# A change to a kernel

A Trainium2 kernel in raw Bass. Each change is traced through the code before it is run; then its result is given, and at the end why.

## The inputs

From the reference program:

~~~python
kernel_name = 'mk_vit_tower_cls_d2_tok_img768_r4_31c7b2'
~~~

The reference program's inputs, by name, type and shape:

~~~text
x: float32 [32, 3, 128, 128]
cls_tok: float32 [1, 1, 192]
L0_tok_a1_n1g: float32 [147]
L0_tok_a1_n1b: float32 [147]
L0_tok_a1_kqvw: float32 [147, 192]
L0_tok_a1_kqvb: float32 [192]
L0_tok_a1_projw: float32 [64, 64]
L0_tok_a1_projb: float32 [64]
L0_tok_a1_n2g: float32 [64]
L0_tok_a1_n2b: float32 [64]
L0_tok_a1_w1: float32 [64, 64]
L0_tok_a1_b1: float32 [64]
L0_tok_a1_w2: float32 [64, 64]
L0_tok_a1_b2: float32 [64]
L0_tok_a1_w: float32 [32, 64]
L0_tok_a2_n1g: float32 [576]
L0_tok_a2_n1b: float32 [576]
L0_tok_a2_kqvw: float32 [576, 192]
L0_tok_a2_kqvb: float32 [192]
L0_tok_a2_projw: float32 [64, 64]
L0_tok_a2_projb: float32 [64]
L0_tok_a2_n2g: float32 [64]
L0_tok_a2_n2b: float32 [64]
L0_tok_a2_w1: float32 [64, 64]
L0_tok_a2_b1: float32 [64]
L0_tok_a2_w2: float32 [64, 64]
L0_tok_a2_b2: float32 [64]
L0_tok_a2_w: float32 [32, 64]
L0_tok_proj_w: float32 [576, 192]
L0_tok_proj_b: float32 [192]
L0_attn_QW_w: float32 [192, 192]
L0_attn_QW_b: float32 [192]
L0_attn_KW_w: float32 [192, 192]
L0_attn_KW_b: float32 [192]
L0_attn_VW_w: float32 [192, 192]
L0_attn_VW_b: float32 [192]
L0_attn_OW_w: float32 [192, 192]
L0_attn_OW_b: float32 [192]
L0_ffn_ln1_g: float32 [192]
L0_ffn_ln1_b: float32 [192]
L0_ffn_qkv_w: float32 [576, 192]
L0_ffn_proj_w: float32 [192, 192]
L0_ffn_proj_b: float32 [192]
L0_ffn_ln2_g: float32 [192]
L0_ffn_ln2_b: float32 [192]
L0_ffn_gate_w: float32 [8, 192]
L0_ffn_gate_b: float32 [8]
L0_ffn_w1: float32 [8, 768, 192]
L0_ffn_b1: float32 [8, 768]
L0_ffn_w2: float32 [8, 192, 768]
L0_ffn_b2: float32 [8, 192]
L1_attn_A_w1: float32 [192, 384]
L1_attn_A_b1: float32 [384]
L1_attn_A_w2: float32 [384, 16]
L1_attn_A_b2: float32 [16]
L1_attn_B_w1: float32 [192, 384]
L1_attn_B_b1: float32 [384]
L1_attn_B_w2: float32 [384, 16]
L1_attn_B_b2: float32 [16]
L1_attn_C_w1: float32 [192, 384]
L1_attn_C_b1: float32 [384]
L1_attn_C_w2: float32 [384, 16]
L1_attn_C_b2: float32 [16]
L1_attn_d_w1: float32 [192, 192]
L1_attn_d_b1: float32 [192]
L1_attn_d_w2: float32 [192, 192]
L1_attn_d_b2: float32 [192]
L1_attn_D_param: float32 [192]
L1_attn_log_dt: float32 [192]
L1_ffn_Wg: float32 [8, 192]
L1_ffn_bg: float32 [8]
L1_ffn_W1: float32 [8, 469, 192]
L1_ffn_W2: float32 [8, 469, 192]
L1_ffn_W3: float32 [8, 192, 469]
~~~

## The kernel

This version passes the check below. Parts that the changes do not touch are left out, as marked.

~~~python
from contextlib import ExitStack
import concourse.bass as bass
from concourse import mybir
from concourse.alu_op_type import AluOpType as ALU
ACT = mybir.ActivationFunctionType
F32 = mybir.dt.float32
I32, U32 = mybir.dt.int32, mybir.dt.uint32
AX_X = mybir.AxisListType.X
PARTS = 128
BANK = 512
IMAGES, CHANNELS, SIDE = 32, 3, 128
EMB, FEATS = 64, 32
EPS = 1e-5
def dram(ap, offset, dims):
    return bass.AP(ap.tensor, offset, [list(d) for d in dims])
# ... lines 16 to 18 left out
def wait(eng, sem, n):
    if not isinstance(n, int) or n > 0:
        eng.wait_ge(sem, n)
class Stage:
    def __init__(self, nc, ctx, name):
        self.nc, self.ctx, self.name = nc, ctx, name
    def sbuf(self, name, shape, dtype=F32):
        return self.ctx.enter_context(self.nc.sbuf_tensor(f"{self.name}_{name}", shape, dtype))
    def psum(self):
        return self.ctx.enter_context(self.nc.psum_tensor(f"{self.name}_psum", [PARTS, 8 * BANK], F32))
    def sem(self, name):
        return self.nc.alloc_semaphore(name=f"{self.name}_{name}")
# ... lines 31 to 64 left out
def performer(nc, name, src, dst, w, first, image=None):
# ... lines 66 to 75 left out
    COLS = 256
    with ExitStack() as ctx:
        st = Stage(nc, ctx, name)
        ps = st.psum()
        ident = st.sbuf("ident", [PARTS, PARTS])
# ... lines 81 to 115 left out
        with ExitStack() as ctx2:
# ... lines 117 to 129 left out
            g2 = s2.sbuf("g2", [PARTS, 1])
# ... lines 131 to 137 left out
            pad = PaddedImage(nc, s2, image, src) if first else None
# ... lines 139 to 181 left out
            def _(act):
                if first:
                    pad.inside(act, s_sent)
                    pad.edges(act)
                    pad.arrived(act)
                act.wait_ge(s_ready, 1)
                for i in range(early):
                    load(act, i, i)
            @block.gpsimd
            def _(pool):
                make_identity(nc, pool, ident, s_id)
# ... lines 193 to 274 left out
        G = st.sbuf("G", [PARTS, tiles // 2, PARTS])
# ... lines 276 to 293 left out
        def live(i):
            return 0 <= i < steps if isinstance(i, int) else True
        def schedule(eng, body):
            for t in range(6):
                body(t, t % 2)
            with eng.Fori(6, steps, 2) as t:
                body(t, 0)
                body(t + 1, 1)
            for t in range(steps, steps + 4):
                body(t, t % 2)
        block = ctx.enter_context(nc.Block())
# ... lines 305 to 326 left out
            def body(t, p):
                if live(t) and not (isinstance(t, int) and t < early):
                    load(sp, t, p)
                if isinstance(t, int) and t == 1:
                    border()
                if live(t - 4):
                    store(t - 4, p)
# ... lines 334 to 467 left out
        def _(act):
            def body(t, p):
# ... lines 470 to 482 left out
                def squares(q):
# ... lines 484 to 492 left out
                    nc.scalar.copy(v1[:, tl, 0:EMB], KQ[q][:, :, 2 * EMB:3 * EMB]).then_inc(s["v"], 1)
                if live(m) and quads == 2:
                    squares(0)
                if live(k):
                    act.wait_ge(s["kv"], k + 1)
                    kv = KV.rearrange("p (i f) -> p i f", f=FEATS)
                    nc.scalar.copy(kvT[:].rearrange("p (i r) f -> p i r f", i=own), spread(kv, 2, 4 // own)).then_inc(s["kvs"], 1)
                if live(k):
                    act.wait_ge(s["qt"], k + 1)
                    nc.scalar.copy(RQ[:, 256:256 + PARTS * quads], bank(7)[:, 256:256 + PARTS * quads]).then_inc(s["rq"], 1)
                if live(l):
                    act.wait_ge(s["yt"], l + 1)
                    nc.scalar.copy(yT[:].rearrange("p t c -> p (t c)"), bank(7, half)).then_inc(s["yts"], 1)
                if live(l):
                    act.wait_ge(s["m1"], l + 1)
                    nc.scalar.activation(G[:].rearrange("p t c -> p (t c)"), bank(0, half), ACT.Gelu, bias=b1[:, 0:1]).then_inc(s["gelu"], 1)
# ... lines 509 to 512 left out
        def _(pe):
            def main_transposes(m):
# ... lines 515 to 517 left out
                for q in range(nt):
                    c0, rows = ktiles[0] if first else ktiles[q]
# ... lines 520 to 621 left out
def patches(nc, name, image, rows_c, dst, w):
    quads, tiles, steps = 2, 8, IMAGES
    KERN, MAIN, REM, SLOT = 147, 126, 21, 32
    COLS = 256
# ... lines 626 to 630 left out
    with ExitStack() as ctx:
        st = Stage(nc, ctx, name)
        ps = st.psum()
        ident = st.sbuf("ident", [PARTS, PARTS])
# ... lines 635 to 647 left out
        s = {n: st.sem(n) for n in names}
# ... lines 649 to 651 left out
        def copy(eng, i, p):
            eng.dma_start(dram(rows_c, i * IMG + 2 * LINE, [(SIDE, CHANNELS), (LINE, SIDE), (1, SIDE)]),
                          dram(image, i * (CHANNELS * SIDE * SIDE), [(SIDE * SIDE, CHANNELS), (SIDE, SIDE), (1, SIDE)])).then_inc(s["copied%d" % p], 16)
# ... lines 655 to 662 left out
        with ExitStack() as ctx2:
            s2 = Stage(nc, ctx2, name + "_prep")
            s_w, s_v, s_id, s_ready, s_small, s_clear, s_mask, s_raw, s_gain, s_mean, s_wide, s_kq, s_kqs, s_feat, s_wb, s_b1, s_row, s_gb, s_pad = (
                s2.sem(n) for n in ("w", "v", "id", "ready", "small", "clear", "mask", "raw", "gain", "mean", "wide", "kq", "kqs", "feat", "wb", "b1", "row", "gb", "pad"))
            gb = s2.sbuf("gb", [2, KERN])
# ... lines 668 to 683 left out
            g2 = s2.sbuf("g2", [PARTS, 1])
# ... lines 685 to 689 left out
            def _(sp):
                ctx2.enter_context(nc.allow_non_contiguous_dma(reason="columns of a few hundred gains and biases"))
                sp.wait_ge(s_wide, 1)
                for n, frm in enumerate(("n1g", "n1b")):
                    sp.dma_start(gb[n:n + 1, :], dram(w[frm], 0, [(1, 1), (1, KERN)])).then_inc(s_gb, 16)
# ... lines 695 to 716 left out
            def _(act):
                copy(act, 0, 0)
                act.wait_ge(s["edge"], 1)
                for end in (0, SIDE + 2):
                    act.dma_start(dram(rows_c, end * LINE, [(IMG, IMAGES), (1, 2 * LINE)]), zeros[:]).then_inc(s_pad, 16)
                copy(act, 1, 1)
                act.wait_ge(s_pad, 32)
                for i in range(EARLY):
                    act.wait_ge(s["edge"], i + 2)
                    load(act, i, i)
            @block.gpsimd
            def _(pool):
                make_identity(nc, pool, ident, s_id)
                nc.gpsimd.memset(w1[:], 0.0).then_inc(s_clear, 1)
                nc.gpsimd.memset(w2[:], 0.0).then_inc(s_clear, 1)
                nc.gpsimd.memset(projw1[:], 0.0).then_inc(s_clear, 1)
                nc.gpsimd.memset(pbcol[:], 0.0).then_inc(s_clear, 1)
                nc.gpsimd.memset(C64[:], 0.0).then_inc(s_mask, 1)
                pool.wait_ge(s_mask, 1)
                for b in range(2):
                    nc.gpsimd.memset(C64[EMB * b:EMB * b + EMB, EMB * b:EMB * b + EMB], -1.0 / EMB).then_inc(s_mask, 1)
            @block.vector
            def _(dve):
# ... lines 740 to 756 left out
                dve.wait_ge(s_gb, 16 * NG)
# ... lines 758 to 784 left out
                nc.vector.tensor_scalar(w1[:], w1[:], g2[:, 0:1], None, ALU.mult).then_inc(s_row, 1)
# ... lines 786 to 847 left out
        G = st.sbuf("G", [PARTS, tiles // 2, PARTS])
# ... lines 849 to 862 left out
        def live(i):
            return 0 <= i < steps if isinstance(i, int) else True
        def schedule(eng, body, end=steps):
            for t in range(6):
                body(t, t % 2)
            with eng.Fori(6, end, 2) as t:
                body(t, 0)
                body(t + 1, 1)
            for t in range(end, steps + 4):
                body(t, t % 2)
        block = ctx.enter_context(nc.Block())
# ... lines 874 to 887 left out
            def body(t, p):
                if live(t + 1) and not (isinstance(t, int) and t < EARLY - 1):
                    copy(sp, t + 1, 1 - p)
                if live(t) and not (isinstance(t, int) and t < EARLY):
                    load(sp, t, p)
                if isinstance(t, int) and t == 1:
                    border()
                if live(t - 4):
                    store(t - 4, p)
# ... lines 897 to 1006 left out
        def _(act):
            def body(t, p):
                m, k, l = t - 1, t - 2, t - 3
                if live(m):
                    act.wait_ge(s["trans"], 3 * m + 1)
                    nc.scalar.copy(RQ[:, 0:256], bank(3)[:, 0:256]).then_inc(s["rem"], 1)
                    for q in range(quads):
                        act.wait_ge(s["trans"], 3 * m + 2 + q)
                        nc.scalar.copy(hT[0:MAIN, q, :], ps[0:MAIN, q * BANK:(q + 1) * BANK]).then_inc(s["tback"], 1)
# ... lines 1016 to 1019 left out
                def squares(q):
# ... lines 1021 to 1028 left out
                    nc.scalar.copy(v1[1 - p][:, tl, 0:EMB], KQ[q][:, :, 2 * EMB:3 * EMB]).then_inc(s["v"], 1)
                if live(m):
                    squares(0)
                if live(k):
                    act.wait_ge(s["kv"], k + 1)
                    nc.scalar.copy(kvT[:], spread(KV, 1, 4)).then_inc(s["kvs"], 1)
                if live(k):
                    act.wait_ge(s["qt"], k + 1)
                    nc.scalar.copy(RQ[:, 256:256 + PARTS * quads], bank(7)[:, 256:256 + PARTS * quads]).then_inc(s["rq"], 1)
                if live(l):
                    act.wait_ge(s["yt"], l + 1)
                    nc.scalar.copy(yT[:].rearrange("p t c -> p (t c)"), bank(7, half)).then_inc(s["yts"], 1)
                if live(l):
                    act.wait_ge(s["m1"], l + 1)
                    nc.scalar.activation(G[:].rearrange("p t c -> p (t c)"), bank(0, half), ACT.Gelu, bias=b1[:, 0:1]).then_inc(s["gelu"], 1)
# ... lines 1044 to 1157 left out
DIM, SEQ, HALF = 192, 65, 96
TOKENS = IMAGES * SEQ
TILE, NTILE = 104, 20
def project(nc, src, dst, w, b, cls):
    steps, dim, taps = IMAGES // 2, 576, 9
    ktiles = [(128 * k, 128) for k in range(4)] + [(512, 65)]
    with ExitStack() as ctx:
        st = Stage(nc, ctx, "proj")
        ps = st.psum()
        ident = st.sbuf("ident", [PARTS, PARTS])
# ... lines 1168 to 1170 left out
        XT = st.sbuf("XT", [PARTS, 5, PARTS])
        O = [st.sbuf(f"O{p}", [PARTS, DIM]) for p in range(2)]
        s_w, s_id, s_ones, s_cls = st.sem("w"), st.sem("id"), st.sem("ones"), st.sem("cls")
        s_in = [st.sem(f"in{p}") for p in range(DEPTH)]
        s_out = [st.sem(f"out{p}") for p in range(2)]
        s_t, s_ts, s_t5, s_mm, s_o = st.sem("t"), st.sem("ts"), st.sem("t5"), st.sem("mm"), st.sem("o")
        block = ctx.enter_context(nc.Block())
# ... lines 1178 to 1202 left out
        def _(pool):
            make_identity(nc, pool, ident, s_id)
            for x in X:
                last = nc.gpsimd.memset(x[:, dim:], 1.0)
            last.then_inc(s_ones, 1)
        @block.tensor
        def _(pe):
            pe.wait_ge(s_id, 2)
            pe.wait_ge(s_ones, 1)
            for i in range(steps + 1):
                if i < steps:
# ... lines 1214 to 1216 left out
                    for k, (c0, rows) in enumerate(ktiles):
                        nc.tensor.transpose(ps[0:rows, PARTS * k:PARTS * k + PARTS], X[i % DEPTH][:, c0:c0 + rows], ident[:]).then_inc(s_t, 1)
# ... lines 1219 to 1229 left out
        def _(act):
            for i in range(steps):
                act.wait_ge(s_t, 5 * i + 4)
                nc.scalar.copy(XT[:, 0:4, :].rearrange("p k c -> p (k c)"), ps[:, 0:BANK]).then_inc(s_ts, 1)
        @block.vector
        def _(dve):
            for i in range(steps):
                dve.wait_ge(s_t, 5 * i + 5)
                nc.vector.tensor_copy(XT[0:EMB + 1, 4, :], ps[0:EMB + 1, BANK:BANK + PARTS]).then_inc(s_t5, 1)
                dve.wait_ge(s_mm, i + 1)
                wait(dve, s_out[i % 2], 16 * (i // 2))
                nc.vector.tensor_copy(O[i % 2][:], ps[:, (2 + i % 2) * BANK:(2 + i % 2) * BANK + DIM]).then_inc(s_o, 1)
# ... lines 1242 to 1253 left out
def attention(nc, name, src, raw, rows, known, stats, w, second):
    HG = 6
    with ExitStack() as ctx:
        st = Stage(nc, ctx, name)
        ident = st.sbuf("ident", [PARTS, PARTS])
# ... lines 1259 to 1266 left out
        with ExitStack() as ctx2:
# ... lines 1268 to 1275 left out
            s_w, s_mask, s_own, s_t, s_ts, s_b, s_c, s_g, s_qk, s_e, s_v, s_vs = (
                s2.sem(n) for n in ("w", "mask", "own", "t", "ts", "b", "c", "g", "qk", "e", "v", "vs"))
            COLS, NCH, WB = 416, 5, 4
# ... lines 1279 to 1318 left out
            def _(pe):
# ... lines 1320 to 1334 left out
                if second:
                    pe.wait_ge(s_g, 5)
# ... lines 1337 to 1357 left out
            def _(act):
# ... lines 1359 to 1362 left out
                if second:
                    act.wait_ge(s_t, 5)
                    for m in range(3):
                        nc.scalar.copy(WT[HALF:HALF + 1, 1, m, :], ps[HALF:HALF + 1, (WB + m) * BANK:(WB + m) * BANK + DIM]).then_inc(s_g, 1)
                    for kb in range(2):
                        nc.scalar.activation(WT[0:HALF, kb, 0:3, :], WT[0:HALF, kb, 0:3, :], ACT.Identity, scale=g[:, kb:kb + 1]).then_inc(s_g, 1)
# ... lines 1369 to 1374 left out
            def _(dve):
                if second:
                    nc.vector.memset(bpad[:], 0.0).then_inc(s_c, 1)
                nc.vector.memset(oT[HALF:HALF + 1, :, :], 1.0)
                dve.wait_ge(s_mask, 3)
                for e in range(2):
                    nc.vector.reduce_sum(own[:, e:e + 1], mask[:, e::2], axis=AX_X).then_inc(s_own, 1)
                norm.normalise(dve)
                for n, (mat, g_, c) in enumerate(jobs):
                    dve.wait_ge(s_qk, n + 1)
                    nc.vector.tensor_copy((qT, kT)[mat][:, g_, COLS * c:COLS * c + COLS], ps[0:HALF, (WB + n % 4) * BANK:(WB + n % 4) * BANK + COLS]).then_inc(s_e, 1)
        with ExitStack() as ctx2:
# ... lines 1387 to 1405 left out
            s = {n: s2.sem(n) for n in names}
# ... lines 1407 to 1412 left out
            def _(pool):
                for t in range(PAIRS + 2):
                    n, m = t - 1, t - 2
                    if 0 <= n < PAIRS:
                        pool.wait_ge(s["rs"], n + 1)
                        wait(pool, s["pt"], 3 * (n - 1))
                        nc.gpsimd.tensor_tensor(P[n % 2][:], E[n % 2][:], spread(rs[n % 2][:], 2, SEQ), ALU.mult).then_inc(s["p"], 1)
                    if 0 <= m < PAIRS:
                        pool.wait_ge(s["lT"], 1)
                        wait(pool, s["av"], m - 1)
                        nc.gpsimd.tensor_copy(pT[m % 2][:, :, :, MAIN], lateP[:, 2 * m * SLOTS:2 * (m + 1) * SLOTS].rearrange("p (n s) -> p s n", n=2)).then_inc(s["late"], 1)
# ... lines 1424 to 1461 left out
            def _(act):
                for t in range(PAIRS + 3):
# ... lines 1464 to 1473 left out
                    if t == 0:
                        act.wait_ge(s["lsc"], 1)
                        nc.scalar.copy(lateS[:], bL).then_inc(s["lcol"], 1)
# ... lines 1477 to 1479 left out
                    if t == 2:
                        act.wait_ge(s["lback"], 1)
                        nc.scalar.copy(lateP[:], bL).then_inc(s["lT"], 1)
# ... lines 1483 to 1537 left out
        with ExitStack() as ctx2:
            s2 = Stage(nc, ctx2, name + "_last")
            ps = s2.psum()
            s_pr, s_res = s2.sem("pr"), s2.sem("res")
            block = ctx2.enter_context(nc.Block())
            @block.tensor
            def _(pe):
                for i in range(NTILE):
                    wait(pe, s_res, i - 7)
                    for kb in range(2):
                        last = nc.tensor.matmul(ps[0:TILE, (i % 8) * BANK:(i % 8) * BANK + DIM], oT[0:HALF + kb, kb, TILE * i:TILE * i + TILE],
                                                WT[0:HALF + kb, kb, 3, :], start=(kb == 0), stop=(kb == 1))
                    last.then_inc(s_pr, 1)
            @block.vector
            def _(dve):
                for i in range(NTILE):
                    dve.wait_ge(s_pr, i + 1)
                    nc.vector.tensor_tensor(rows[:, i, :], ps[0:TILE, (i % 8) * BANK:(i % 8) * BANK + DIM], rows[:, i, :], ALU.add).then_inc(s_res, 1)
                    if i >= 1:
                        dve.wait_ge(s_res, i)
                        nc.vector.bn_stats(stats[:, i - 1, :], rows[:, i - 1, :])
                dve.wait_ge(s_res, NTILE)
                nc.vector.bn_stats(stats[:, NTILE - 1, :], rows[:, NTILE - 1, :])
STATE = 16
class NormedColumns:
# ... lines 1563 to 1565 left out
    def __init__(self, nc, st, ps, src, rows, xT, ident, xn, affine=None, raw=None, known=None):
        self.nc, self.ps, self.src, self.rows, self.xT, self.ident, self.xn = nc, ps, src, rows, xT, ident, xn
# ... lines 1568 to 1573 left out
        self.gb = st.sbuf("norm_gb", [HALF, 2, 2])
        self.loaded, self.gains, self.ident_done, self.consts, self.stat, self.moment, self.root, self.normed, self.in_psum, self.turned = (
            st.sem("norm_" + n) for n in ("loaded", "gains", "ident", "consts", "stat", "moment", "root", "normed", "in_psum", "turned"))
    def load(self, sp):
        if self.src is not None:
            sp.dma_start(self.rows[:], dram(self.src, 0, [(DIM, TILE), (TILE * DIM, NTILE), (1, DIM)])).then_inc(self.loaded, 16)
        if self.affine:
            with self.nc.allow_non_contiguous_dma(reason="columns of the norm's gain and bias"):
                for n in range(2):
                    for kb in range(2):
                        sp.dma_start(self.gb[:, n, kb:kb + 1], dram(self.affine[n], HALF * kb, [(1, HALF), (1, 1)])).then_inc(self.gains, 16)
# ... lines 1585 to 1612 left out
    def turn(self, pe, then=None):
# ... lines 1614 to 1626 left out
    def copy(self, act):
        if self.affine:
            act.wait_ge(self.gains, 64)
        for n in range(self.COPIES):
            g, kb = n // 2, n % 2
            act.wait_ge(self.in_psum, n + 1)
            out = self.xT[0:HALF, kb, self.PER * TILE * g:self.PER * TILE * (g + 1)]
            got = self.ps[0:HALF, (1 + n % self.BANKS) * BANK:(1 + n % self.BANKS) * BANK + self.PER * TILE]
            if self.affine:
                self.nc.scalar.activation(out, got, ACT.Identity, scale=self.gb[:, 0, kb:kb + 1], bias=self.gb[:, 1, kb:kb + 1]).then_inc(self.turned, 1)
            else:
                self.nc.scalar.copy(out, got).then_inc(self.turned, 1)
def state_space(nc, name, rows, known, stats, gains, bandc, w):
    GROUP = 4 * SEQ
# ... lines 1641 to 1643 left out
    COLS = IMAGES * SPAN
# ... lines 1645 to 1653 left out
    with ExitStack() as ctx:
        st = Stage(nc, ctx, name)
        ident = st.sbuf("ident", [PARTS, PARTS])
# ... lines 1657 to 1662 left out
        s_rep = st.sem("rep")
        with ExitStack() as ctx2:
            s2 = Stage(nc, ctx2, name + "_mlp")
            xT = s2.sbuf("xT", [HALF + 1, 2, TOKENS])
            W1 = s2.sbuf("W1", [HALF + 1, 2, 1344])
# ... lines 1668 to 1676 left out
            hid = [s2.sbuf(f"hid{p}", [PARTS, NL1, GROUP]) for p in range(2)]
            BC = s2.sbuf("BC", [32 + STATE, COLS])
            ratio = s2.sbuf("ratio", [HALF, 2, TOKENS])
            G = s2.sbuf("G", [HALF, 2, COLS])
# ... lines 1681 to 1683 left out
            s_w, s_l1, s_act, s_l2, s_e2, s_sc, s_dt, s_c, s_edge, s_one, s_dtr, s_sel, s_exp, s_cl, s_ln, s_gain, s_skip = (
                s2.sem(n) for n in ("w", "l1", "act", "l2", "e2", "sc", "dt", "c", "edge", "one", "dtr", "sel", "exp", "cl", "ln", "gain", "skip"))
# ... lines 1686 to 1689 left out
            def _(sp):
# ... lines 1691 to 1694 left out
                for m in "ABCd":
                    wide = DIM if m == "d" else 2 * DIM
                    sp.dma_start(W1[0:HALF, :, c:c + wide], dram(w[m + "_w1"], 0, [(wide, HALF), (HALF * wide, 2), (1, wide)])).then_inc(s_w, 16)
                    sp.dma_start(W1[HALF:HALF + 1, 1, c:c + wide], dram(w[m + "_b1"], 0, [(wide, 1), (1, wide)])).then_inc(s_w, 16)
# ... lines 1699 to 1718 left out
                for kb in range(2):
                    sp.wait_ge(s_gain, kb + 1)
                    sp.dma_start(dram(gains, kb * HALF * COLS, [(COLS, HALF), (1, COLS)]), G[:, kb, :]).then_inc(s_sc, 16)
                sp.wait_ge(s_sc, 64)
            @block.gpsimd
            def _(pool):
# ... lines 1725 to 1732 left out
                nc.gpsimd.memset(G[:].rearrange("p k (i c) -> p k i c", c=SPAN)[:, :, :, 0:1], 0.0).then_inc(s_edge, 1)
# ... lines 1734 to 1765 left out
            def l1(ft):
                return (PARTS * ft, PARTS) if ft < 9 else (9 * PARTS + HALF * (ft - 9), HALF)
            @block.tensor
            def _(pe):
# ... lines 1770 to 1773 left out
                def layer2(g):
                    pe.wait_ge(s_act, NL1 * (g + 1))
                    wait(pe, s_e2, NB2 * g)
                    for k in range(3):
                        for i, (_, slot, ft) in enumerate(slots):
                            last = nc.tensor.matmul(ps[32 * slot:32 * slot + STATE, 4 * BANK:4 * BANK + GROUP], W2[:, i, k, :], hid[g % 2][:, ft + k, :],
                                                    start=(k == 0), stop=(k == 2))
                            if k == 2:
                                last.then_inc(s_l2, 1)
                    for mb in range(2):
# ... lines 1784 to 1786 left out
                        last.then_inc(s_l2, 1)
                for g in range(groups):
                    for ft in range(NL1):
                        c0, rows_ = l1(ft)
# ... lines 1791 to 1796 left out
                        last.then_inc(s_l1, 1)
# ... lines 1798 to 1801 left out
            def _(act):
# ... lines 1803 to 1807 left out
                def evacuate2(g):
                    act.wait_ge(s_l2, NL2 * g + 3)
# ... lines 1810 to 1819 left out
                    for mb in range(2):
                        act.wait_ge(s_l2, NL2 * g + 4 + mb)
                        nc.scalar.activation(ratio[:, mb, GROUP * g:GROUP * (g + 1)], ps[0:HALF, (5 + mb) * BANK:(5 + mb) * BANK + GROUP], ACT.Identity,
                                             bias=b2d[:, mb:mb + 1]).then_inc(s_e2, 1)
                for g in range(groups):
                    for ft in range(NL1):
                        _, rows_ = l1(ft)
                        n = NL1 * g + ft
                        act.wait_ge(s_l1, n + 1)
                        if g >= 2 and ft == 0:
                            act.wait_ge(s_l2, NL2 * (g - 1))
                        nc.scalar.activation(hid[g % 2][0:rows_, ft, :], ps[0:rows_, (n % 4) * BANK:(n % 4) * BANK + GROUP],
                                             ACT.Silu).then_inc(s_act, 1)
# ... lines 1833 to 1841 left out
        with ExitStack() as ctx2:
# ... lines 1843 to 1849 left out
            s_gr = [s2.sem(f"gr{p}") for p in range(NEWEST)]
            s_e, s_coef, s_x, s_scan, s_prod, s_acc, s_ev, s_lay, s_ld = (
                s2.sem(n) for n in ("e", "coef", "x", "scan", "prod", "acc", "ev", "lay", "ld"))
# ... lines 1853 to 1877 left out
            def _(pool):
                pool.wait_ge(s_rep, 32)
                for n in range(UNITS):
                    _, _, cols = unit(n)
                    pool.wait_ge(s_scan, n + 1)
                    wait(pool, s_acc, n - 1)
                    nc.gpsimd.tensor_tensor(prod[n % 2][:], S[n % 2][:], crep[:, cols], ALU.mult).then_inc(s_prod, 1)
# ... lines 1885 to 1901 left out
            def _(act):
                def evacuate(e):
                    act.wait_ge(s_acc, 4 * (e + 1))
                    nc.scalar.copy(yS[:, e, :].rearrange("p (i c) -> p i c", c=SEQ), tokens(Y[e % 2])).then_inc(s_ev, 1)
                for n in range(UNITS):
                    act.wait_ge(s_e, n + 1)
                    nc.scalar.activation(E[n % 2], E[n % 2], ACT.Exp).then_inc(s_coef, 1)
                    if n % 4 == 2 and n >= 6:
                        evacuate((n - 6) // 4)
                evacuate(UNITS // 4 - 1)
# ... lines 1912 to 1933 left out
        with ExitStack() as ctx2:
            s2 = Stage(nc, ctx2, name + "_last")
            ps = s2.psum()
            s_t, s_res = s2.sem("t"), s2.sem("res")
            block = ctx2.enter_context(nc.Block())
            @block.tensor
            def _(pe):
                for i in range(NTILE):
                    wait(pe, s_res, i - 7)
                    for kb in range(2):
                        c = (i % 8) * BANK + HALF * kb
                        last = nc.tensor.transpose(ps[0:TILE, c:c + HALF], yT[:, kb, TILE * i:TILE * i + TILE], ident[0:HALF, 0:HALF])
                    last.then_inc(s_t, 1)
            @block.vector
            def _(dve):
                for i in range(NTILE):
                    dve.wait_ge(s_t, i + 1)
                    nc.vector.tensor_tensor(rows[:, i, :], ps[0:TILE, (i % 8) * BANK:(i % 8) * BANK + DIM], rows[:, i, :], ALU.add).then_inc(s_res, 1)
                    if i >= 1:
                        dve.wait_ge(s_res, i)
                        nc.vector.bn_stats(stats[:, i - 1, :], rows[:, i - 1, :])
                dve.wait_ge(s_res, NTILE)
                nc.vector.bn_stats(stats[:, NTILE - 1, :], rows[:, NTILE - 1, :])
EXPERTS = 8
def experts(nc, name, rows, base, h_out, known, stats, xs, ys, w, gated):
    slots = 1 if gated else 2
    ntiles = (slots * TOKENS + PARTS - 1) // PARTS + EXPERTS - 1
    ntiles += ntiles % 2
    hidden = 469 if gated else 768
# ... lines 1963 to 1969 stand in the diff
        st = Stage(nc, ctx, name)
        source = st.sbuf("source", [PARTS, ntiles], U32)
        target = st.sbuf("target", [PARTS, ntiles], U32)
        score = [st.sbuf(f"score{k}", [TILE, NTILE]) for k in range(slots)]
        texp = st.sbuf("texp", [1, ntiles], I32)
        ident = st.sbuf("ident", [PARTS, PARTS])
        W1 = st.sbuf("W1", [HALF + 1, 2, EXPERTS, 2 * cut])
        W2 = st.sbuf("W2", [PARTS, nft, EXPERTS, DIM])
        B2 = None if gated else st.sbuf("B2", [PARTS, EXPERTS, DIM])
        with ExitStack() as ctx2:
# ... lines 1980 to 1983 left out
            norm = NormedColumns(nc, s2, ps, None, rows, xT, ident, xn, None if gated else (w["lng"], w["lnb"]), known=known)
            zeros = s2.sbuf("zeros", [1, XW])
            graw = s2.sbuf("graw", [EXPERTS, DIM + 1])
            GT = s2.sbuf("GT", [HALF + 1, 2, EXPERTS])
# ... lines 1988 to 2020 left out
            s_g, s_keep, s_zero, s_gt, s_gts, s_lg, s_cst, s_v, s_oh, s_rank, s_slot, s_exp, s_inv, s_up = (
                s2.sem(n) for n in ("g", "keep", "zero", "gt", "gts", "lg", "cst", "v", "oh", "rank", "slot", "exp", "inv", "up"))
            parts1 = 2 if gated else 1
            raw1 = [s2.sbuf(f"raw1{p}", [PARTS, parts1, nft, DIM]) for p in range(2)]
            raw2 = [s2.sbuf(f"raw2{p}", [HALF, 2, hidden]) for p in range(2)]
            s_in = [s2.sem(f"in{p}") for p in range(2)]
            s_b, s_t, s_e, s_gate = s2.sem("b"), s2.sem("t"), s2.sem("e"), s2.sem("gate")
            whole = hidden // PARTS
            left = hidden - whole * PARTS
            jobs = []
            for part in range(parts1):
                for kb in range(2):
                    for f0 in range(0, nft, 4):
                        jobs.append((1, part, kb, fts[f0:f0 + 4]))
            for f0, (c0, k) in enumerate(fts):
                jobs.append((2, f0, 0, [(c0, k)]))
# ... lines 2037 to 2052 left out
            def _(sp):
                norm.load(sp)
                with nc.allow_non_contiguous_dma(reason="eight biases"):
                    sp.dma_start(graw[:, 0:DIM], w["gate_w"]).then_inc(s_g, 16)
                    sp.dma_start(graw[:, DIM:], dram(w["gate_b"], 0, [(1, EXPERTS), (1, 1)])).then_inc(s_g, 16)
                def body(e, p):
                    wait(sp, s_t, njobs * (e - 1))
                    sp.sem_inc(s_gate, 1)
                    for part in range(parts1):
                        frm = w["w1"][part]
                        sp.dma_start(raw1[p][:, part, 0:whole, :], dram(frm, e * (hidden * DIM), [(DIM, PARTS), (PARTS * DIM, whole), (1, DIM)])).then_inc(s_in[p], 16)
                        if left:
                            sp.dma_start(raw1[p][0:left, part, whole, :], dram(frm, e * (hidden * DIM) + whole * PARTS * DIM, [(DIM, left), (1, DIM)])).then_inc(s_in[p], 16)
                    sp.dma_start(raw2[p][:], dram(w["w2"], e * (hidden * DIM), [(hidden, HALF), (HALF * hidden, 2), (1, hidden)])).then_inc(s_in[p], 16)
                first_experts(body)
                if not gated:
                    sp.dma_start(W1[HALF:HALF + 1, 1, :, :].rearrange("p e c -> p (e c)"), dram(w["b1"], 0, [(EXPERTS * hidden, 1), (1, EXPERTS * hidden)])).then_inc(s_b, 16)
# ... lines 2070 to 2074 left out
                if gated:
                    sp.dma_start(dram(xs, XW + DIM, [(XW, TILE), (TILE * XW, NTILE), (1, DIM)]), rows[:]).then_inc(s_keep, 16)
                other_experts(sp, body)
                if not gated:
                    sp.wait_ge(s_b, 32)
                sp.wait_ge(s_keep, 48 if gated else 32)
# ... lines 2081 to 2099 left out
            def _(pe):
                def body(e, p):
                    pe.wait_ge(s_in[p], 16 * ndma * (e - p + 2) // 2 if isinstance(e, int) else (e - p) * (8 * ndma) + 16 * ndma)
                    for n, (kind, a, kb, ts) in enumerate(jobs):
                        wait(pe, s_e, njobs * e + n - (nbanks - 1))
                        b = (3 + n % nbanks) * BANK
                        if kind == 1:
                            for f, (c0, k) in enumerate(ts):
                                last = nc.tensor.transpose(ps[0:HALF, b + PARTS * f:b + PARTS * f + k],
                                                           raw1[p][0:k, a, c0 // PARTS, HALF * kb:HALF * kb + HALF], ident[0:k, 0:k])
                        else:
                            c0, k = ts[0]
# ... lines 2112 to 2115 left out
                pe.wait_ge(s_g, 32)
# ... lines 2117 to 2119 left out
                last.then_inc(s_gt, 1)
                first_experts(body)
                pe.wait_ge(s_gts, 1)
                def logits(g):
                    pe.wait_ge(norm.turned, 2 * (g + 1))
                    for i in range(norm.PER * g, norm.PER * (g + 1)):
                        for kb in range(2):
                            last = nc.tensor.matmul(ps[0:TILE, 2 * EXPERTS + EXPERTS * i:2 * EXPERTS + EXPERTS * i + EXPERTS],
                                                    xT[0:HALF + kb, kb, TILE * i:TILE * i + TILE], GT[0:HALF + kb, kb, :], start=(kb == 0), stop=(kb == 1))
                    last.then_inc(s_lg, 1)
                norm.turn(pe, logits)
# ... lines 2131 to 2145 left out
            def _(dve):
# ... lines 2147 to 2151 left out
                dve.wait_ge(s_gt, 1)
                nc.vector.tensor_copy(GT[0:HALF, 0, :], ps[0:HALF, 0:EXPERTS])
                nc.vector.tensor_copy(GT[:, 1, :], ps[0:HALF + 1, EXPERTS:2 * EXPERTS]).then_inc(s_gts, 1)
# ... lines 2155 to 2213 left out
                if gated:
# ... lines 2215 to 2227 left out
            def _(act):
                def body(e, p):
                    for n, (kind, a, kb, ts) in enumerate(jobs):
                        act.wait_ge(s_t, njobs * e + n + 1)
                        b = (3 + n % nbanks) * BANK
                        if kind == 1:
                            c0 = a * hidden + ts[0][0]
                            k = sum(x[1] for x in ts)
                            to = W1[0:HALF, kb, bass.ds(e, 1), c0:c0 + k].rearrange("p a c -> p (a c)")
                            nc.scalar.copy(to, ps[0:HALF, b:b + k]).then_inc(s_e, 1)
                        else:
                            k = ts[0][1]
                            to = W2[0:k, a, bass.ds(e, 1), :].rearrange("p a c -> p (a c)")
                            nc.scalar.copy(to, ps[0:k, b:b + DIM]).then_inc(s_e, 1)
                first_experts(body)
                norm.copy(act)
                other_experts(act, body)
                if slots == 2:
                    act.wait_ge(s_rank, 1)
                    act.wait_ge(s_oh, 1)
                    act.wait_ge(s_slot, 1)
                    nc.scalar.activation(score[1][:], score[1][:], ACT.Exp).then_inc(s_exp, 1)
        with ExitStack() as ctx2:
            s2 = Stage(nc, ctx2, name + "_tiles")
            ps = s2.psum()
            RING = 4
# ... lines 2254 to 2277 stand in the diff
            def made(p):
                return ps[:, (5 + p) * BANK:(5 + p) * BANK + DIM]
            def live(i):
                return 0 <= i < ntiles if isinstance(i, int) else True
            def schedule(eng, body):
                for t in range(RING):
                    body(t, t)
                with eng.Fori(RING, ntiles - RING + 1, RING) as t:
                    for n in range(RING):
                        body(t + n, n)
                for t in range(ntiles, ntiles + 2):
                    body(t, t % RING)
            def landed(t, n):
                return 16 * (t // RING + 1) if isinstance(t, int) else (t - n) * (16 // RING) + 16
# ... lines 2292 to 2312 stand in the diff
                    if t < ntiles:
                        wait(pool, s_y if gated else s_xt, t - RING + 1)
                        nc.gpsimd.indirect_dma_start(out=X[t % RING][:], out_offset=None, in_=dram(xs, 0, [(XW, TOKENS + 1), (1, XW)]),
                                                     in_offset=bass.IndirectOffsetOnAxis(ap=source[:, t:t + 1], axis=0)).then_inc(s_in[t % RING], 16)
                def scatter(t):
                    pool.wait_ge(s_y, t + 1)
                    wait(pool, s_out[(t - 1) % 2], 16 * ((t + 1) // 2))
                    if gated:
                        nc.gpsimd.indirect_dma_start(out=h_out, out_offset=bass.IndirectOffsetOnAxis(ap=target[:, t:t + 1], axis=0),
                                                     in_=Y[t % 2][:], in_offset=None, bounds_check=TOKENS - 1, oob_is_err=False).then_inc(s_out[t % 2], 16)
                    else:
                        nc.gpsimd.indirect_dma_start(out=dram(ys, 0, [(DIM, ROWS + TOKENS + 1), (1, DIM)]),
                                                     out_offset=bass.IndirectOffsetOnAxis(ap=target[:, t:t + 1], axis=0),
                                                     in_=Y[t % 2][:], in_offset=None).then_inc(s_out[t % 2], 16)
                for t in range(RING - 1):
                    gather(t)
                for t in range(ntiles):
                    gather(t + RING - 1)
                    scatter(t)
                for p in range(2):
                    pool.wait_ge(s_out[p], 16 * ntiles // 2)
            @block.tensor
            def _(pe):
                def turn(t, n):
                    pe.wait_ge(s_in[n], landed(t, n))
                    wait(pe, s_xts, t)
                    for kb in range(2):
                        last = nc.tensor.transpose(turned(kb), X[n][:, HALF * kb:HALF * kb + HALF], ident[:])
# ... lines 2341 to 2350 stand in the diff
                                                start=(f == 0), stop=(f == nft - 1))
                    last.then_inc(s_l2, 1)
                def body_direct(t, n):
                    p = n % 2
                    m, k = t - 1, t - 2
                    if live(t):
# ... lines 2357 to 2399 stand in the diff
                    act.wait_ge(s_gb, 64)
                def body_direct(t, n):
# ... lines 2402 to 2428 stand in the diff
                def columns(t, p):
                    dve.wait_ge(s_xt, t + 1)
                    wait(dve, s_l1, 2 * (t - 1))
                    for kb in range(2):
                        if gated:
                            last = nc.vector.tensor_copy(XT[p][0:HALF, kb, :], turned(kb))
                        else:
                            last = nc.vector.tensor_scalar(XT[p][0:HALF, kb, :], turned(kb), gb[:, 0, kb:kb + 1], gb[:, 1, kb:kb + 1], ALU.mult, ALU.add)
                    last.then_inc(s_xts, 1)
                def finish(k, n):
                    p = n % 2
                    if not gated:
                        e = expert(dve, k)
                    dve.wait_ge(s_l2, k + 1)
                    if not isinstance(k, int) or k >= 2:
                        dve.wait_ge(s_out[p], 16 * (k // 2) if isinstance(k, int) else (k - p) * 8)
                    if gated:
                        nc.vector.tensor_tensor(Y[p][:], made(p), X[n][:, DIM:2 * DIM], ALU.add).then_inc(s_y, 1)
                    else:
                        nc.vector.tensor_tensor(Y[p][:], made(p), B2[:, bass.ds(e, 1), :].rearrange("p a c -> p (a c)"), ALU.add).then_inc(s_y, 1)
                def body(t, n):
                    p = n % 2
# ... lines 2451 to 2472 stand in the diff
        with ExitStack() as ctx2:
            s2 = Stage(nc, ctx2, name + "_sum")
            Yg = [s2.sbuf(f"Y{k}", [TILE, NTILE, DIM]) for k in range(slots)]
            PIECES = 5
            per = NTILE // PIECES
            s_ga = [[s2.sem(f"ga{k}{i}") for i in range(PIECES)] for k in range(slots)]
            s_v = s2.sem("v")
            block = ctx2.enter_context(nc.Block())
            @block.sync
            def _(sp):
                for q in range(PIECES):
                    for k in range(slots):
                        sp.dma_start(Yg[k][:, per * q:per * q + per, :],
                                     dram(ys, (ROWS * k + 1 + TILE * per * q) * DIM, [(DIM, TILE), (TILE * DIM, per), (1, DIM)])).then_inc(s_ga[k][q], 16)
            @block.vector
            def _(dve):
                n = 0
                for q in range(PIECES):
                    for k in range(slots):
                        dve.wait_ge(s_ga[k][q], 16)
                        wait(dve, s_v, n)
                        for i in range(per * q, per * q + per):
                            nc.vector.scalar_tensor_tensor(rows[:, i, :], Yg[k][:, i, :], score[k][:, i:i + 1], rows[:, i, :], ALU.mult, ALU.add).then_inc(s_v, 1)
                            n += 1
                    dve.wait_ge(s_v, n)
                    for i in range(per * q, per * q + per):
                        nc.vector.bn_stats(stats[:, i, :], rows[:, i, :])
def tower(nc, a, out):
# ... lines 2501 to 2515 left out
    second = {"w": {c: (a["L0_ffn_qkv_w"], DIM * i) for i, c in enumerate("qkv")}, "b": {"o": a["L0_ffn_proj_b"]},
              "lng": a["L0_ffn_ln1_g"], "lnb": a["L0_ffn_ln1_b"]}
    second["w"]["o"] = (a["L0_ffn_proj_w"], 0)
# ... lines 2519 to 2527 left out
    with nc.sbuf_tensor("stats_a", [TILE, NTILE, 6], F32) as stats_a, nc.sbuf_tensor("stats_b", [TILE, NTILE, 6], F32) as stats_b, \
            nc.sbuf_tensor("h_b", [TILE, NTILE, DIM], F32) as h_b:
        with nc.sbuf_tensor("h_a", [TILE, NTILE, DIM], F32) as h_a:
            with nc.cleanup_on_exit():
                attention(nc, "at", h0, None, h_a, None, stats_a, first, False)
            with nc.cleanup_on_exit():
                attention(nc, "fa", None, h_a, h_b, stats_a, stats_b, second, True)
# ... lines 2535 to 2550 left out
~~~

## The check

Each version is built for the chip and then run in the instruction-level simulator with its race detector on. The run must end, and the outputs must be finite and agree with the reference within bounds. A version can fail by a data race, a semaphore race, a deadlock, NaN or inf, wrong values, a read of memory that it has not written, or a refusal by the build. The simulator fills memory that was never written with NaN and refuses most reads of bytes that still belong to an earlier tile. The race detector takes semaphore waits and drains, with what follows from them, as order. Queue order serves between TensorE's matmuls and transposes, except in the row-tile case below; on another engine it does not order a compute instruction's write after an earlier compute instruction's read, whatever the distance. It also counts as data races, when nothing orders them, two engines on one PSUM bank and 32-partition quadrant, reads included; two matmuls from different row tiles of one tiling mode into one bank and quadrant; and two Pool instructions in which different Q7 cores both read or both write the same 16 partitions, the cores being counted from each operand's start partition. A wait on an engine's compute instruction covers its earlier compute instructions. Most reads of SBUF or PSUM bytes last written under another tensor's name are refused, padding included.

## Change 1, to the kernel above

~~~diff
--- before.py
+++ after.py
@@ -1963,7 +1963,6 @@
     fts = [(c, min(PARTS, hidden - c)) for c in range(0, hidden, PARTS)]
     nft = len(fts)
     cut = hidden if gated else 384
-    direct = not gated
     ROWS = 4096
     XW = 2 * DIM if gated else DIM
     with ExitStack() as ctx:
@@ -2254,24 +2253,17 @@
             X = [s2.sbuf(f"X{p}", [PARTS, XW]) for p in range(RING)]
             XT = [s2.sbuf(f"XT{p}", [HALF + 1, 2, PARTS]) for p in range(2)]
             GT = [s2.sbuf(f"GT{p}", [PARTS, nft, PARTS]) for p in range(2)]
-            mine = [s2.sbuf(f"mine{p}", [HALF + 1, 2, hidden]) for p in range(RING)] if direct else None
-            G = None if direct else s2.sbuf("G", [PARTS, hidden])
-            act_out = s2.sbuf("act_out", [PARTS, hidden]) if gated else G
+            mine = [s2.sbuf(f"mine{p}", [HALF + 1, 2, cut + PARTS * nft]) for p in range(RING)]
+            act_out = s2.sbuf("act_out", [PARTS, nft, PARTS]) if gated else None
             Y = [s2.sbuf(f"Y{p}", [PARTS, DIM]) for p in range(2)]
             gb = s2.sbuf("gb", [HALF, 2, 2])
             s_in = [s2.sem(f"in{p}") for p in range(RING)]
             s_mine = [s2.sem(f"mine{p}") for p in range(RING)]
             s_out = [s2.sem(f"out{p}") for p in range(2)]
-            s_gb, s_xt, s_xts, s_l1, s_g1, s_g2, s_gt, s_gts, s_l2, s_y = (
-                s2.sem(n) for n in ("gb", "xt", "xts", "l1", "g1", "g2", "gt", "gts", "l2", "y"))
-            s_g = s_g2 if gated else s_g1
-            gper = 1 if gated else 2
+            s_gb, s_pad, s_xt, s_xts, s_l1, s_g1, s_g2, s_l2, s_y = (
+                s2.sem(n) for n in ("gb", "pad", "xt", "xts", "l1", "g1", "g2", "l2", "y"))
             def turned(kb):
                 return ps[0:HALF, PARTS * kb:PARTS * kb + PARTS]
-            def across(f, n):
-                return ps[:, BANK + PARTS * f:BANK + PARTS * (f + n)]
-            def hid(c):
-                return ps[:, (3 + c) * BANK:(3 + c) * BANK + cut]
             def hidT(p, f, n):
                 c = (1 + 2 * p) * BANK + PARTS * f
                 return ps[:, c:c + PARTS * n]
@@ -2292,21 +2284,22 @@
             def expert(eng, i):
                 return eng.value_load(texp[0:1, i:i + 1] if isinstance(i, int) else texp[0:1, bass.ds(i, 1)], min_val=0, max_val=EXPERTS - 1)
             block = ctx2.enter_context(nc.Block())
-            if not gated:
-                @block.sync
-                def _(sp):
+            ncopy = 1 if gated else 2
+            @block.sync
+            def _(sp):
+                if not gated:
                     with nc.allow_non_contiguous_dma(reason="columns of the norm's gain and bias"):
                         for n, m in enumerate(("lng", "lnb")):
                             for kb in range(2):
                                 sp.dma_start(gb[:, n, kb:kb + 1], dram(w[m], HALF * kb, [(1, HALF), (1, 1)])).then_inc(s_gb, 16)
-                    def body(t, n):
-                        if live(t):
-                            wait(sp, s_l1, 2 * (t - RING + 1))
-                            e = expert(sp, t)
-                            sp.dma_start(mine[n][0:HALF, :, :], W1[0:HALF, :, bass.ds(e, 1), :].rearrange("p k a c -> p k (a c)")).then_inc(s_mine[n], 16)
-                            sp.dma_start(mine[n][HALF:HALF + 1, 1, :], W1[HALF:HALF + 1, 1, bass.ds(e, 1), :].rearrange("p a c -> p (a c)")).then_inc(s_mine[n], 16)
-                    if direct:
-                        schedule(sp, body)
+                def body(t, n):
+                    if live(t):
+                        wait(sp, s_l1, 2 * (t - RING + 1))
+                        e = expert(sp, t)
+                        sp.dma_start(mine[n][0:HALF, :, 0:2 * cut], W1[0:HALF, :, bass.ds(e, 1), :].rearrange("p k a c -> p k (a c)")).then_inc(s_mine[n], 16)
+                        if not gated:
+                            sp.dma_start(mine[n][HALF:HALF + 1, 1, 0:2 * cut], W1[HALF:HALF + 1, 1, bass.ds(e, 1), :].rearrange("p a c -> p (a c)")).then_inc(s_mine[n], 16)
+                schedule(sp, body)
             @block.gpsimd
             def _(pool):
                 def gather(t):
@@ -2341,10 +2334,10 @@
                     last.then_inc(s_xt, 1)
                 def second(k, p):
                     e = expert(pe, k)
-                    if direct:
+                    if gated:
+                        pe.wait_ge(s_g2, k + 1)
+                    else:
                         pe.wait_ge(s_g1, 2 * k + 2)
-                    else:
-                        pe.wait_ge(s_gts, 2 * k + 2)
                     wait(pe, s_y, k - 1)
                     for f, (c0, w_) in enumerate(fts):
                         last = nc.tensor.matmul(made(p), GT[p][0:w_, f, :], W2[0:w_, f, bass.ds(e, 1), :].rearrange("p a c -> p (a c)"),
@@ -2357,43 +2350,25 @@
                         turn(t, n)
                     if live(m):
                         q = (n - 1) % RING
-                        pe.wait_ge(s_mine[q], 2 * landed(m, q))
+                        pe.wait_ge(s_mine[q], ncopy * landed(m, q))
                         pe.wait_ge(s_xts, m + 1)
-                        wait(pe, s_g1, 2 * (m - 1))
-                        for f in range(nft):
+                        if gated:
+                            wait(pe, s_g2, m - 1)
+                        else:
+                            wait(pe, s_g1, 2 * (m - 1))
+                        for f in range(2 * nft if gated else nft):
+                            c = (f // nft) * cut + PARTS * (f % nft)
                             for kb in range(2):
-                                last = nc.tensor.matmul(hidT(1 - p, f, 1), mine[q][0:HALF + kb, kb, PARTS * f:PARTS * f + PARTS],
-                                                        XT[1 - p][0:HALF + kb, kb, :], start=(kb == 0), stop=(kb == 1))
-                            if f in (3, nft - 1):
+                                w_ = HALF if gated else HALF + kb
+                                last = nc.tensor.matmul(hidT(1 - p, f, 1), mine[q][0:w_, kb, c:c + PARTS],
+                                                        XT[1 - p][0:w_, kb, :], start=(kb == 0), stop=(kb == 1))
+                            if f == 3 or f == (2 * nft if gated else nft) - 1:
                                 last.then_inc(s_l1, 1)
                     if live(k):
                         second(k, p)
-                def body_turned(t, n):
-                    p = n % 2
-                    m = t - 1
-                    if live(t):
-                        turn(t, n)
-                    if live(m):
-                        pe.wait_ge(s_g, gper * t)
-                        wait(pe, s_gts, 2 * m)
-                        for f, (c0, k) in enumerate(fts):
-                            last = nc.tensor.transpose(ps[0:k, BANK + PARTS * f:BANK + PARTS * f + PARTS], G[:, c0:c0 + k], ident[:])
-                        last.then_inc(s_gt, 1)
-                    if live(t):
-                        e = expert(pe, t)
-                        pe.wait_ge(s_xts, t + 1)
-                        wait(pe, s_g1, t if gated else 2 * t)
-                        if gated:
-                            wait(pe, s_g2, t)
-                        for c in range(2):
-                            for kb in range(2):
-                                k = HALF if kb == 0 or gated else HALF + 1
-                                last = nc.tensor.matmul(hid(c), XT[p][0:k, kb, :], W1[0:k, kb, bass.ds(e, 1), cut * c:cut * c + cut].rearrange("p a c -> p (a c)"),
-                                                        start=(kb == 0), stop=(kb == 1))
-                            last.then_inc(s_l1, 1)
-                    if live(m):
-                        second(m, 1 - p)
-                schedule(pe, body_direct if direct else body_turned)
+                if gated:
+                    pe.wait_ge(s_pad, RING)
+                schedule(pe, body_direct)
             @block.scalar
             def _(act):
                 if not gated:
@@ -2402,27 +2377,22 @@
                     p = n % 2
                     m = t - 1
                     if live(m):
+                        if gated:
+                            act.wait_ge(s_l1, 2 * m + 1)
+                            wait(act, s_g2, m)
+                            nc.scalar.activation(act_out[:].rearrange("p f c -> p (f c)"), hidT(1 - p, 0, nft), ACT.Silu).then_inc(s_g1, 1)
+                            return
                         wait(act, s_l2, m - 1)
                         for c, (f, w_) in enumerate(((0, 4), (4, nft - 4))):
                             act.wait_ge(s_l1, 2 * m + c + 1)
                             nc.scalar.activation(GT[1 - p][:, f:f + w_, :].rearrange("p f c -> p (f c)"), hidT(1 - p, f, w_), ACT.Gelu).then_inc(s_g1, 1)
-                def body_turned(t, n):
-                    p = n % 2
-                    m = t - 1
-                    if live(m) and nft > 4:
-                        act.wait_ge(s_gt, t)
-                        wait(act, s_l2, m - 1)
-                        nc.scalar.copy(GT[1 - p][:, 4:, :].rearrange("p f c -> p (f c)"), across(4, nft - 4)).then_inc(s_gts, 1)
-                    if live(t):
-                        for c in range(1 if gated else 2):
-                            act.wait_ge(s_l1, 2 * t + c + 1)
-                            if c == 0:
-                                wait(act, s_g2 if gated else s_gt, t)
-                            nc.scalar.activation(act_out[:, cut * c:cut * c + cut], hid(c), ACT.Silu if gated else ACT.Gelu).then_inc(s_g1, 1)
-                schedule(act, body_direct if direct else body_turned)
+                schedule(act, body_direct)
             @block.vector
             def _(dve):
-                if not gated:
+                if gated:
+                    for p in range(RING):
+                        nc.vector.memset(mine[p][:, :, 2 * cut:], 0.0).then_inc(s_pad, 1)
+                else:
                     for p in range(2):
                         nc.vector.memset(XT[p][HALF:HALF + 1, :, :], 1.0)
                     dve.wait_ge(s_gb, 64)
@@ -2451,22 +2421,14 @@
                     m, k = t - 1, t - 2
                     if live(t):
                         columns(t, p)
-                    if live(m) and not direct:
-                        dve.wait_ge(s_gt, t)
+                    if live(m) and gated:
+                        dve.wait_ge(s_l1, 2 * m + 2)
+                        dve.wait_ge(s_g1, m + 1)
                         wait(dve, s_l2, m - 1)
-                        if gated:
-                            nc.vector.tensor_copy(GT[1 - p][:, 0:3, :].rearrange("p f c -> p (f c)"), across(0, 3)).then_inc(s_gts, 1)
-                            w_ = fts[3][1]
-                            nc.vector.tensor_copy(GT[1 - p][0:w_, 3, :], ps[0:w_, BANK + 3 * PARTS:BANK + 4 * PARTS]).then_inc(s_gts, 1)
-                        else:
-                            nc.vector.tensor_copy(GT[1 - p][:, 0:4, :].rearrange("p f c -> p (f c)"), across(0, 4)).then_inc(s_gts, 1)
+                        nc.vector.tensor_tensor(GT[1 - p][:].rearrange("p f c -> p (f c)"), act_out[:].rearrange("p f c -> p (f c)"),
+                                                hidT(1 - p, nft, nft), ALU.mult).then_inc(s_g2, 1)
                     if live(k):
                         finish(k, (n - 2) % RING)
-                    if live(t) and gated:
-                        dve.wait_ge(s_l1, 2 * t + 2)
-                        dve.wait_ge(s_g1, t + 1)
-                        wait(dve, s_gt, t)
-                        nc.vector.tensor_tensor(G[:], act_out[:], hid(1), ALU.mult).then_inc(s_g2, 1)
                 schedule(dve, body)
         if gated:
             return
~~~

### Trace

1. Hunks in order.
- H1 removes `direct`.
- H2 makes `mine` unconditional with shape `[HALF + 1, 2, cut + PARTS * nft]`, drops `G`, `across`, `hid`, `s_gt`, `s_gts`, reshapes `act_out` to `[PARTS, nft, PARTS]`, adds `s_pad`.
- H3 runs the SP body in both modes, writes `mine[n][..., 0:2 * cut]`, adds `ncopy`.
- H4 makes `second` wait on `s_g2` when gated.
- H5 extends the TensorE `body_direct` to gated with `2 * nft` matmul groups, removes `body_turned`, adds the `s_pad` wait.
- H6 adds a gated Silu from `hidT(1 - p, 0, nft)` into `act_out`.
- H6 also adds four pad memsets on `mine`.
- H7 replaces the `GT` copies and the `G` product by one product into `GT[1 - p]`.

2. Numbers. Gated: `hidden = cut = 469`, `nft = 4`, last tile 85 wide, `ntiles = (2080 + 127) // 128 + 7 = 24`, `mine` width 981, `2 * cut = 938`. Ungated: `cut = 384`, `nft = 6`, `ntiles = 40`, `mine` width 1152 against 768 before. The loop is `Fori(4, 21, 4)` for gated: t = 4 to 23, then the tail 24, 25.

3. Does the ungated path change its arithmetic? `f // nft` is 0, so `c = PARTS * f`, columns 0 to 767, all written by the DMA into `0:2 * cut`. `w_ = HALF + kb`, and `s_l1` rises at f = 3 and 5 as before. Only the row pitch differs; the 384 extra columns are never read.

4. Does the ungated stage still fit? Bytes per partition: `W1` 2·8·768·4 = 49152, `W2` 6·8·192·4 = 36864, `B2` 6144, `X` 3072, `XT` 2048, `GT` 6144, `mine` 4·2·1152·4 = 36864, `Y` 1536, small tensors about 1200, `h_b` 15360, stats 960. The sum is about 159 KB, or 175 KB with `h_a` live. The Trainium skill, SBUF — State Buffer, gives about 208 KiB usable. Gated: `W1` 60032, `W2` 24576, `mine` 31392, `X` 6144, others about 11000, rows up to 31680: about 165 KB. Other tensors of `tower` are left out. The printed ones leave over 30 KB.

5. Are the gated `mine` reads written and in bounds? `c` takes 0, 128, 256, 384, 469, 597, 725, 853; the last read ends at 981, exactly the width. Columns 0 to 937 of rows `0:HALF` come from the DMA, columns 938 to 980 from `memset(mine[p][:, :, 2 * cut:], 0.0)`. `pe.wait_ge(s_pad, RING)` needs all four VectorE increments. DMA and memset touch disjoint columns. Row 96 is not read, since `w_ = HALF`. The source `W1[0:HALF, kb, e, a * hidden + ...]` is written for a = 0, 1 by the earlier block's ScalarE copies, covering 938 columns.

6. Do the overhanging columns spoil values? Group f = 3 reads columns 384 to 511: 85 of the first matrix, then 43 of the second. Group f = 7 reads 85 of the second matrix and 43 zeros. Partitions 85 to 127 of `GT[:, 3, :]` become Silu of a finite value times 0. `second` reads `GT[p][0:w_, f, :]` with `w_ = 85`, so those rows are unused. Silu applies to the first matrix and the product to the second, as `hid(0)` and `hid(1)` did.

7. PSUM banks. `hidT(p, f, n)` starts at `(1 + 2 * p) * BANK + PARTS * f`. Set 0: f 0 to 3 in bank 1, f 4 to 7 in bank 2. Set 1: banks 3 and 4. `turned` is bank 0, `made` banks 5 and 6. Tile m uses set `m % 2`. ScalarE reads the first bank after `s_l1 >= 2 * m + 1`, while TensorE writes the second bank; VectorE reads the second after `2 * m + 2`. Each group's two matmuls are consecutive, so a later `start` clears bits only of finished groups. All operands start at partition 0. The product has one PSUM input, which is legal.

8. Can TensorE overwrite a set still being read? Tile m waits `s_g2 >= m - 1`, the product of tile m − 2. That product waited `s_g1 >= m - 1`, the Silu of m − 2. For m = 2 the wait is 1: product 0, after Silu 0. For m = 23 it is 22: product 21. Both banks are free. For m = 0, 1 `wait` skips.

9. `act_out`, single buffer. Silu m waits `s_g2 >= m`, so product m − 1 has finished reading; product m waits `s_g1 >= m + 1`. One increment per tile on each, totals 24.

10. `GT[m % 2]`. The product waits `s_l2 >= m - 1`, `second(m - 2)` done; `second(k)` waits `s_g2 >= k + 1`. The last, k = 23 at t = 25, needs 24, which is reached.

11. `mine` ring. SP tile t waits `s_l1 >= 2 * (t - 3)`: at t = 4 that is 2, tile 0's last matmul; at t = 23 it is 40, tile 19's. TensorE waits `1 * landed(m, q)`: m = 0 gives 16; t = 4, n = 0 gives m = 3, q = 3, (3 − 3)·4 + 16 = 16; t = 5 gives m = 4, q = 0, 32. One DMA per slot use matches. The next DMA on a slot follows matmuls that follow this wait, so only one increment can meet it.

12. Removed waits. The old product sat last in the VectorE body; `s_gt` and `s_gts` guarded only `G` and bank 1 transposes, both gone. `XT[t % 2]` is rewritten after `s_l1 >= 2 * (t - 1)`, tile t − 2 complete, and read after `s_xts >= m + 1`. Bank 0 keeps `wait(pe, s_xts, t)`. `X` reuse waits `s_y >= t - 3`, after `finish(t - 4)`. Neighbouring VectorE instructions write `XT`, `GT`, `Y`, all distinct.

13. Does a cycle form? TensorE step t: `turn(t)` needs columns t − 1; matmuls t − 1 need product t − 3; `second(t - 2)` needs product t − 2 (VectorE step t − 1, which needs TensorE step t − 1 and Silu t − 2) and `finish(t - 3)`. VectorE step t needs TensorE step t, Silu t − 1, which needs product t − 2, and, in `finish(t - 2)`, `scatter(t - 4)`. Pool issues `gather(t + 3)` needing `s_y >= t`, then `scatter(t)` needing `s_y >= t + 1`. `finish(t)` needs `turn(t + 2)`, whose gather precedes `scatter(t - 1)`, and `scatter(t - 2)`. At t = 0 gathers 0 to 3 go unhindered. Every wait points backwards.

14. Build matters. The `return` in the ScalarE body ends only that call. The SP DMA with a register offset now moves runs of 938 elements, element-aligned; on register use for `value_load` the Trainium skill does not say, and the gated TensorE body now loads one expert per tile instead of two. Removed names have no printed remaining use.

15. Weighing. No printed access is left unordered, unwritten or out of bounds, and no count fails. The riskiest new access is the f = 7 read of `mine[q][0:96, kb, 853:981]`, closed by the pad memset and `pe.wait_ge(s_pad, RING)`. The remaining risk is SBUF held by unprinted tensors. The version is expected to pass.

Verdict before the run: it passes the check (chance of passing: 85 in 100).

### Result

The version passed the check. It also gave the right result on a Trainium2 chip.

## Why change 1 passed

A near version deadlocked:

~~~text
DeadlockException: Deadlock detected!
simulate(): machine quiescent with 5 timeline(s) still parked — deadlock:
  Core 0: PE waits for PL, PL waits for DVE, DVE waits for PE.
  The program has branches, so an instruction said to be still to come may never run.
  Core 0: PE is stuck at I-10502 (EventSemaphore, just before kernel.py:2333): moe_tiles_in0 (Sem130) is 16 and must be >= 32. PL I-10094 (DMACopy, kernel.py:2308) would add 16, but comes 3 instructions after I-10089, where PL is stuck; 8 more instructions would add to it.
[cut]
~~~

From that version to this one:

~~~diff
--- before.py
+++ after.py
@@ -2360,7 +2360,7 @@
                             c = (f // nft) * cut + PARTS * (f % nft)
                             for kb in range(2):
-                                k = HALF if gated else HALF + kb
-                                last = nc.tensor.matmul(hidT(1 - p, f, 1), mine[q][0:k, kb, c:c + PARTS],
-                                                        XT[1 - p][0:k, kb, :], start=(kb == 0), stop=(kb == 1))
+                                w_ = HALF if gated else HALF + kb
+                                last = nc.tensor.matmul(hidT(1 - p, f, 1), mine[q][0:w_, kb, c:c + PARTS],
+                                                        XT[1 - p][0:w_, kb, :], start=(kb == 0), stop=(kb == 1))
                             if f == 3 or f == (2 * nft if gated else nft) - 1:
                                 last.then_inc(s_l1, 1)
~~~

The change holds most narrowly in the TensorE `body_direct`. There `m, k = t - 1, t - 2` is set at the top and `second(k, p)` reads `k` at the bottom, with the new matmul loop between them. The loop names its width `w_`, so `k` keeps the tile index.

The near version wrote `k = HALF if gated else HALF + kb` there. Ungated, the loop ends with `k = 97`. At t = 1 to 3 `live(97)` is false, since `ntiles` is 40, so `second(0)` and `second(1)` are never issued and `s_l2` stays 0.

The rule comes from the code's waits: a wait on an increment never issued stalls the chain.
- VectorE stops in `finish(0)` at `dve.wait_ge(s_l2, k + 1)`, so `s_y` stays 0.
- Pool stops in `scatter(0)` at `pool.wait_ge(s_y, t + 1)`, ahead of `gather(4)`.
- TensorE's `turn(4, 0)` waits for `landed(4, 0) = 32` on `s_in[0]`, which holds 16.

This matches "moe_tiles_in0 (Sem130) is 16 and must be >= 32". The cut message gives the semaphore only for TensorE's wait. It names the same chain, "PE waits for PL, PL waits for DVE, DVE waits for PE", and the other two waits are read from the code. The stage is likely the ungated one: tiles 4 to 36 give nine gathers on slot 0, matching I-10094 and "8 more instructions".

The trace in hindsight. Two steps hold a false detail, and neither changes the verdict. Step 12 says `s_gts` guarded only `G` and the bank 1 transposes, but `second` also waited on it before reading `GT[p]`; `s_g2` now does that, as step 10 shows. Step 13 says `second(t - 2)` needs `finish(t - 3)`, but `wait(pe, s_y, k - 1)` with k = t − 2 is met by `finish(t - 4)`. Step 13 decided it, showing every wait met by an earlier increment, with steps 5, 8 and 11 closing the pad, bank and ring risks. Step 13 took `second(t - 2)` as issued without checking that `k` survives the new loop, which is the line the near version broke.

Step 4 rested on left-out tensors and a guess for small ones. The build settles the SBUF doubt and step 14's register doubt.

To carry over. When code from one schedule body is merged into another, check that no name assigned in the new inner loop rebinds a tile index (`m`, `k`) read later in the same body. A `live` test on the rebound value drops instructions and their increments silently.
